# A change to a kernel

A Trainium2 kernel in raw Bass. Each change is traced through the code before it is run; then its result is given, and at the end why.

## The inputs

From the reference program:

~~~python
kernel_name = 'mk_audio_tower_d1_tok_audfeat512_r4_60b278'
~~~

The reference program's inputs, by name, type and shape:

~~~text
x: float32 [64, 750, 2]
L0_tok_W: float32 [256, 128]
L0_tok_b: float32 [128]
L0_tok_gamma: float32 [128]
L0_tok_beta: float32 [128]
L0_attn_W_ih: float32 [512, 128]
L0_attn_W_hh: float32 [512, 128]
L0_attn_b_ih: float32 [512]
L0_attn_b_hh: float32 [512]
L0_ffn_gw1: float32 [128, 64]
L0_ffn_gb1: float32 [64]
L0_ffn_gw2: float32 [64, 8]
L0_ffn_gb2: float32 [8]
L0_ffn_we1: float32 [8, 128, 256]
L0_ffn_be1: float32 [8, 256]
L0_ffn_we2: float32 [8, 256, 128]
L0_ffn_be2: float32 [8, 128]
~~~

## The kernel

This version passes the check below. Parts that the changes do not touch are left out, as marked.

~~~python
from contextlib import ExitStack
import concourse.bass as bass
from concourse import mybir
F32 = mybir.dt.float32
F16 = mybir.dt.float16
U32 = mybir.dt.uint32
ALU = mybir.AluOpType
ACT = mybir.ActivationFunctionType
AX = mybir.AxisListType
P = 128
D = 128
B = 64
STRIDE = 128
PATCHES = 10
CHUNKS = PATCHES + 1
TILES = PATCHES * B // P
NE = 8
HC = 2
G4 = 4
TOK_EPS = 1e-3
LN_EPS = 1e-5
GH = 64
W1 = GH + NE * HC * P
PARTS = 4
PART_ENDS = [0] + [GH + (k + 1) * (W1 - GH) // PARTS for k in range(PARTS)]
HALF1 = PART_ENDS[PARTS // 2]
A_X, A_W = 0, 3 * B
A_COLS = A_W + 2 * D
C_ID, C_BE1, C_IOTA, C_GB1, C_GW2, C_BIH, C_BHH, C_WIH = 0, 128, 144, 152, 153, 161, 165, 169
C_COLS = C_WIH + G4 * D
X_WHH = (CHUNKS - 3) * B
X_COLS = X_WHH + G4 * D
R_BE2, R_TOKB, R_LSTMB = 0, 128, 256
R_COLS = R_LSTMB + G4 * D
EXP1 = float(1 << 23)
HH_TO, HH_BACK = 203 * EXP1, 51 * EXP1
# ... lines 37 to 39 left out
LOADS = ["first", "rows", "affine", "cols", "xrest", "we1a", "we1b", "we2a", "we2b"]
FRONT = (
# ... lines 42 to 46 left out
PER_TILE = (
# ... lines 48 to 51 left out
    + ["hs_turned", "h_added", "ln_stats", "ln_mean", "ln_var", "ln_rstd", "xf_ready", "xf_turned", "xf_hi", "xf_lo"]
    + ["z_done", "z_ready", "logits_done", "top_found", "top_index", "neg_max", "tanh_logits",
       "one_minus", "one_minus_inv", "exps", "exp_sum", "exp_sum_inv", "gap", "gap_tanh", "weight1", "weight2",
       "index_f", "part1", "part2", "comb", "comb_turned", "combT_ready", "bias_done", "acc_begun"]
    + [f"mm1_{e}" for e in range(NE)] + [f"gelu_{e}" for e in range(NE)]
    + [f"mm2_{e}" for e in range(NE)] + [f"acc_{e}" for e in range(NE)]
)
def audio_tower(nc, first, rows, affine, cols, xrest, we1, we2, out):
    with ExitStack() as ctx:
        def sb(name, shape, dt=F32):
            return ctx.enter_context(nc.sbuf_tensor(name, shape, dt))
        def bank(name):
            return ctx.enter_context(nc.psum_tensor(name, [P, 512], F32))
        def sem(name):
            return ctx.enter_context(nc.semaphore(name))
# ... lines 67 to 75 left out
        we1_hi = sb("we1_hi", [P, W1], F16)
        we1_lo = sb("we1_lo", [P, W1], F16)
# ... lines 78 to 87 left out
        res = sb("res", [P, TILES, D])
# ... lines 89 to 95 left out
        xg = sb("xg", [P, TILES, 2, G4, B])
        bias = sb("bias", [P, G4])
        cell = [sb(f"cell{p}", [P, 5, B]) for p in (0, 1)]
        pre = sb("pre", [P, G4, B])
        fi = sb("fi", [P, 2, B])
        tanhc = sb("tanhc", [P, B])
        h2 = sb("h2", [P, 2, B])
        h_hi = sb("h_hi", [P, 2, B], F16)
        h_lo = sb("h_lo", [P, 2, B], F16)
        lnbn = sb("lnbn", [P, 6])
        lnmv = sb("lnmv", [P, 2])
        lnve = sb("lnve", [P, 1])
        lnrs = sb("lnrs", [P, 1])
        xf = sb("xf", [P, D])
        xf_hi = sb("xf_hi", [P, P], F16)
        xf_lo = sb("xf_lo", [P, P], F16)
        zT = sb("zT", [GH + 1, P])
        top = sb("top", [P, NE])
        top_i = sb("top_i", [P, NE], U32)
        top_f = sb("top_f", [P, 2])
        nmax = sb("nmax", [P, 1])
        th = sb("th", [P, NE])
        den = sb("den", [P, NE])
        rden = sb("rden", [P, NE])
        ex = sb("ex", [P, NE])
        esum = sb("esum", [P, 1])
        rsum = sb("rsum", [P, 1])
# ... lines 123 to 125 left out
        tw2 = sb("tw2", [P, 1])
        cp1 = sb("cp1", [P, NE])
        cp2 = sb("cp2", [P, NE])
        comb = sb("comb", [P, NE])
        combT = sb("combT", [NE, P])
        hidT = [sb(f"hidT{k}", [P, HC, P]) for k in range(4)]
        hid_ps = [bank("hid0"), bank("hid1")]
        y_ps = [bank("y0"), bank("y1")]
        gate_ps = bank("gate_ps")
        turn_ps = bank("turn_ps")
        lg_ps = bank("lg_ps")
        cb_ps = bank("cb_ps")
# ... lines 138 to 140 left out
        F = {n: sem(f"f_{n}") for n in FRONT}
        S = {n: sem(n) for n in PER_TILE}
        stored = sem("stored")
        ident = cols_sb[:, C_ID:C_ID + P]
        iota = cols_sb[:, C_IOTA:C_IOTA + NE]
# ... lines 146 to 148 left out
        up_w1 = scale_w1[:, 1:2].bitcast(F32)
# ... lines 150 to 152 left out
        def by_gate(ps, g):
            return ps[:].rearrange("q (s g b) -> q g s b", s=2, g=G4)[:, g]
# ... lines 155 to 174 left out
        def _(pool):
# ... lines 176 to 182 left out
            def rstd_of(t, ln):
                pool.wait_ge(S[f"ve_{ln}"], t + 1)
                nc.gpsimd.tensor_tensor(rstd[:, t:t + 1], ve[:, t:t + 1], neg_half[:], ALU.pow
                                        ).then_inc(S[f"rstd_{ln}"], 1)
            def ln_rstd(t):
                pool.wait_ge(S["ln_var"], t + 1)
                nc.gpsimd.tensor_tensor(lnrs[:], lnve[:], neg_half[:, 0:1], ALU.pow).then_inc(S["ln_rstd"], 1)
            def add_bias(t):
                pool.wait_ge(S["xg"], t + 1)
                nc.gpsimd.tensor_tensor(xg[:, t], xg[:, t], bias[:].unsqueeze(1).unsqueeze(3).to_broadcast([P, 2, G4, B]),
                                        ALU.add).then_inc(S["biased"], 1)
            rstd_of(0, "a")
            rstd_of(0, "b")
            pool.wait_ge(load["cols"], 16)
            nc.gpsimd.tensor_tensor(bias[:], cols_sb[:, C_BIH:C_BIH + G4], cols_sb[:, C_BHH:C_BHH + G4], ALU.add
                                    ).then_inc(F["bias_sum"], 1)
            pool.wait_ge(F["bias_sum"], 1)
            nc.gpsimd.tensor_scalar(bias[:, 1:], bias[:, 1:], 0.5, None, ALU.mult).then_inc(F["bias_half"], 1)
            pool.wait_ge(F["bias_half"], 1)
            for t, ln in ((1, "a"), (1, "b"), (2, "a"), (2, "b"), (3, "a")):
                rstd_of(t, ln)
            ln_rstd(0)
            rstd_of(3, "b")
            rstd_of(4, "a")
            rstd_of(4, "b")
            add_bias(2)
            add_bias(3)
            add_bias(4)
            for t in range(1, TILES):
                ln_rstd(t)
        @block.tensor
        def _(pe):
            def chunks(t, k):
                c = (2 * t + k) * B
                return first_sb[:, c:c + 2 * B] if c < 2 * B else xrest_sb[:, c - 3 * B:c - B]
# ... lines 218 to 228 left out
            def warm(n):
                for _ in range(n):
                    pe.matmul(lg_ps[:, 384:512], idle[:], idle[:], start=True, stop=True)
# ... lines 232 to 235 left out
            def turn_xn(t):
                pe.wait_ge(S["xn"], t + 1)
                if t >= 1:
                    pe.wait_ge(S["xnT"], t)
                pe.transpose(turn_ps[:, 0:P], xn[:, t, :], ident).then_inc(S["turned"], 1)
            def gate_inputs(t):
                pe.wait_ge(S["xnT"], t + 1)
                for g in range(G4):
                    mm = pe.matmul(by_gate(pre_ps[t], g), wih_sb[:, g * D:(g + 1) * D], xnT[:, t, :],
                                   start=t >= 2 and g == 0, stop=True, skip_group_check=True)
                mm.then_inc(S["pre"], 1)
# ... lines 247 to 258 left out
            def turn_h(t):
                pe.wait_ge(S["h_ready1"], t + 1)
                if t >= 1:
                    pe.wait_ge(S["xf_lo"], t)
                pe.transpose(turn_ps[:, 0:P], h2[:].rearrange("q s b -> q (s b)"), ident).then_inc(S["hs_turned"], 1)
            def turn_xf(t):
                pe.wait_ge(S["xf_ready"], t + 1)
                pe.transpose(turn_ps[:, P:2 * P], xf[:], ident).then_inc(S["xf_turned"], 1)
            def three(dst, c0, c1):
                pe.matmul(dst, we1_hi[:, c0:c1], xf_hi[:], start=True, stop=False)
                pe.matmul(dst, we1_hi[:, c0:c1], xf_lo[:], start=False, stop=False)
                return pe.matmul(dst, we1_lo[:, c0:c1], xf_hi[:], start=False, stop=True)
            def split_part(k):
                pe.wait_ge(F["w1_hi"], k + 1)
                pe.wait_ge(F["w1_lo"], k + 1)
            def gate_hidden(t):
                pe.wait_ge(S["xf_hi"], t + 1)
                pe.wait_ge(S["xf_lo"], t + 1)
                if t == 0:
                    split_part(0)
                if t >= 1:
                    pe.wait_ge(S["top_index"], t)
                three(lg_ps[0:GH, 0:P], 0, GH).then_inc(S["z_done"], 1)
            def gate_logits(t):
                pe.wait_ge(S["z_ready"], t + 1)
                pe.matmul(lg_ps[:, P:P + NE], zT[:], cols_sb[0:GH + 1, C_GW2:C_GW2 + NE], start=True, stop=True
                          ).then_inc(S["logits_done"], 1)
            def turn_comb(t):
                pe.wait_ge(S["comb"], t + 1)
                if t >= 1:
                    pe.wait_ge(S["acc_begun"], t)
                pe.transpose(cb_ps[0:NE, 0:P], comb[:], ident).then_inc(S["comb_turned"], 1)
            def expert_bias(t):
                pe.wait_ge(S["combT_ready"], t + 1)
                pe.matmul(cb_ps[:, P:2 * P], combT[:], rows_sb[:, R_BE2:R_BE2 + D], start=True, stop=True
                          ).then_inc(S["bias_done"], 1)
            def mm1(t, e):
                if e >= 2:
                    pe.wait_ge(S[f"gelu_{e - 2}"], t + 1)
                elif t >= 1:
                    pe.wait_ge(S[f"gelu_{NE - 2 + e}"], t)
                if t == 0 and e % 2 == 0:
                    split_part(e // 2)
                for j in range(HC):
                    c = GH + (HC * e + j) * P
                    mm = three(hid_ps[e % 2][:, j * P:(j + 1) * P], c, c + P)
                mm.then_inc(S[f"mm1_{e}"], 1)
            def mm2(t, e):
                pe.wait_ge(S[f"gelu_{e}"], t + 1)
                if e % 2 == 0 and e >= 4:
                    pe.wait_ge(S[f"acc_{e - 3}"], t + 1)
                elif e % 2 == 0 and t >= 1:
                    pe.wait_ge(S[f"acc_{NE - 3 + e}"], t)
                for j in range(HC):
                    mm = pe.matmul(y_ps[e // 2 % 2][:, (e % 2) * D:(e % 2 + 1) * D], hidT[e % 4][:, j, :],
                                   we2_sb[:, e, j, :], start=j == 0, stop=j == 1)
                mm.then_inc(S[f"mm2_{e}"], 1)
# ... lines 316 to 348 left out
            gate_inputs(2)
            warm(WARM[4])
            pe.wait_ge(S["xnT"], 3)
            turn_h(0)
            recur(1, 0)
            warm(WARM[5])
            turn_xf(0)
            warm(WARM[6])
            for n in ("we2a", "we2b"):
                pe.wait_ge(load[n], 16)
            def tile(t, lstm, begin_next):
                gate_hidden(t)
                mm1(t, 0)
                mm1(t, 1)
                if t == 0:
                    turn_xn(3)
                    gate_inputs(3)
                gate_logits(t)
                mm2(t, 0)
                mm1(t, 2)
                mm2(t, 1)
                if lstm:
                    recur(t + 1, 1)
                mm1(t, 3)
                if t == 0:
                    turn_xn(4)
                    gate_inputs(4)
                    pe.wait_ge(S["xg"], 4)
                mm2(t, 2)
                mm1(t, 4)
                if t == 0:
                    pe.wait_ge(S["xg"], 5)
                turn_comb(t)
                mm2(t, 3)
                mm1(t, 5)
                expert_bias(t)
                mm2(t, 4)
                if lstm:
                    turn_h(t + 1)
                mm1(t, 6)
                mm2(t, 5)
                mm1(t, 7)
                mm2(t, 6)
                if begin_next:
                    recur(t + 2, 0)
                mm2(t, 7)
                if lstm:
                    turn_xf(t + 1)
            for t in range(TILES):
                tile(t, t < TILES - 1, t < TILES - 2)
        @block.scalar
        def _(act):
            act.wait_ge(F["neg_half"], 1)
            nc.scalar.activation(tgap[:], neg_half[:], ACT.Gelu).then_inc(F["table"], 1)
            def xnT_copy(t):
                act.wait_ge(S["turned"], t + 1)
                nc.scalar.copy(xnT[:, t, :], turn_ps[:, 0:P]).then_inc(S["xnT"], 1)
            def xg_copy(t):
                act.wait_ge(S["pre"], t + 1)
                nc.scalar.copy(xg[:, t].rearrange("q s g b -> q (s g b)"), pre_ps[t][:]).then_inc(S["xg"], 1)
            def gates(t, p, src, ready, n):
                act.wait_ge(ready, n)
                if t >= 1 or p == 1:
                    act.wait_ge(S[f"h_ready{1 - p}"], t + p)
                nc.scalar.activation(cell[p][:, 1:5, :], src, ACT.Tanh).then_inc(S[f"gates_ready{p}"], 1)
            def tanh_cell(t, p):
                act.wait_ge(S[f"cell_ready{p}"], t + 1)
                if t >= 1 or p == 1:
                    act.wait_ge(S[f"h_ready{1 - p}"], t + p)
                nc.scalar.activation(tanhc[:], cell[1 - p][:, 0, :], ACT.Tanh, scale=0.5
                                     ).then_inc(S[f"tanhc_ready{p}"], 1)
# ... lines 420 to 436 left out
            def w1_high(k):
                c0, c1 = PART_ENDS[k:k + 2]
                if k == 0:
                    act.wait_ge(F["w1_scale"], 1)
                nc.scalar.activation(we1_hi[:, c0:c1], we1_sb[:, c0:c1], ACT.Copy, scale=down_w1
                                     ).then_inc(F["w1_hi"], 1)
# ... lines 443 to 454 left out
            w1_high(1)
            def xf_high(t):
                act.wait_ge(S["xf_turned"], t + 1)
                if t >= 1:
                    act.wait_ge(S[f"mm1_{NE - 1}"], t)
                nc.scalar.activation(xf_hi[:], turn_ps[:, P:2 * P], ACT.Copy, scale=up_w1).then_inc(S["xf_hi"], 1)
            def gelu(t, e):
                act.wait_ge(S[f"mm1_{e}"], t + 1)
                if e >= 4:
                    act.wait_ge(S[f"mm2_{e - 4}"], t + 1)
                elif t >= 1:
                    act.wait_ge(S[f"mm2_{e + 4}"], t)
                for j in range(HC):
                    c = C_BE1 + HC * e + j
                    a = nc.scalar.activation(hidT[e % 4][:, j, :], hid_ps[e % 2][:, j * P:(j + 1) * P], ACT.Gelu,
                                             bias=cols_sb[:, c:c + 1], scale=W1_BACK)
                a.then_inc(S[f"gelu_{e}"], 1)
            def z(t):
                act.wait_ge(S["z_done"], t + 1)
                if t >= 1:
                    act.wait_ge(S["logits_done"], t)
                nc.scalar.activation(zT[0:GH, :], lg_ps[0:GH, 0:P], ACT.Relu, bias=cols_sb[0:GH, C_GB1:C_GB1 + 1],
                                     scale=W1_BACK).then_inc(S["z_ready"], 1)
            def tanh_logits(t):
                act.wait_ge(S["neg_max"], t + 1)
                nc.scalar.activation(th[:], top[:], ACT.Tanh, bias=nmax[:], scale=0.5).then_inc(S["tanh_logits"], 1)
            def tanh_gap(t):
                act.wait_ge(S["gap"], t + 1)
                nc.scalar.activation(tgap[:], ngap[:], ACT.Tanh, scale=-0.5).then_inc(S["gap_tanh"], 1)
            def combT_copy(t):
                act.wait_ge(S["comb_turned"], t + 1)
                if t >= 1:
                    act.wait_ge(S["bias_done"], t)
                nc.scalar.copy(combT[:], cb_ps[0:NE, 0:P]).then_inc(S["combT_ready"], 1)
            def tile(t, lstm):
                if lstm:
                    gates(t + 1, 0, pre[:], S["pre_ready0"], t + 1)
                z(t)
                if lstm:
                    tanh_cell(t + 1, 0)
                gelu(t, 0)
                gelu(t, 1)
                if t == 0:
                    xnT_copy(3)
                    xg_copy(3)
                tanh_logits(t)
                gelu(t, 2)
                tanh_gap(t)
                if lstm:
                    gates(t + 1, 1, pre[:], S["pre_ready1"], t + 2)
                gelu(t, 3)
                if lstm:
                    tanh_cell(t + 1, 1)
                if t == 0:
                    xnT_copy(4)
                    xg_copy(4)
                gelu(t, 4)
                combT_copy(t)
                gelu(t, 5)
                gelu(t, 6)
                gelu(t, 7)
                if lstm:
                    xf_high(t + 1)
            xf_high(0)
            w1_high(2)
            w1_high(3)
            for t in range(TILES):
                tile(t, t < TILES - 1)
        @block.vector
        def _(dve):
            def once(ins, name):
                ins.then_inc(F[name], 1)
                dve.wait_ge(F[name], 1)
            def step(ins, name, t):
                ins.then_inc(S[name], 1)
                dve.wait_ge(S[name], t + 1)
            def centre_scale(dst, src, mean, rs):
                return nc.vector.tensor_scalar(dst, src, mean, rs, ALU.subtract, ALU.mult)
            def cell_update(t, p):
                dve.wait_ge(S[f"gates_ready{p}"], t + 1)
                step(nc.vector.scalar_tensor_tensor(fi[:], cell[p][:, 2:4, :], 1.0, cell[p][:, 0:2, :],
                                                    ALU.add, ALU.mult), f"fi_ready{p}", t)
                nc.vector.scalar_tensor_tensor(cell[1 - p][:, 0, :], fi[:, 0, :], 0.5, fi[:, 1, :],
                                               ALU.mult, ALU.add).then_inc(S[f"cell_ready{p}"], 1)
            def hidden(t, p):
                dve.wait_ge(S[f"tanhc_ready{p}"], t + 1)
                if t >= 1:
                    dve.wait_ge(S[f"rec_done{1 - p}"], t)
                    dve.wait_ge(S["hs_turned"], t)
                o = cell[p][:, 4, :]
                nc.vector.scalar_tensor_tensor(h_hi[:, p, :], o, 1.0, tanhc[:], ALU.add, ALU.mult
                                               ).then_inc(S[f"h_hi{p}"], 1)
                nc.vector.scalar_tensor_tensor(h2[:, p, :], o, 1.0, tanhc[:], ALU.add, ALU.mult
                                               ).then_inc(S[f"h_ready{p}"], 1)
                dve.wait_ge(S[f"h_hi{p}"], t + 1)
                dve.wait_ge(S[f"h_ready{p}"], t + 1)
                nc.vector.tensor_tensor(h_lo[:, p, :], h2[:, p, :], h_hi[:, p, :], ALU.subtract
                                        ).then_inc(S[f"h_lo{p}"], 1)
            def add_pre(t, p):
                if t >= 2 and p == 0:
                    dve.wait_ge(S["biased"], t - 1)
# ... lines 556 to 585 left out
                    named(nc.vector.scalar_tensor_tensor(row, centred[:, t, :], rs, beta, ALU.mult, ALU.add), "res")
# ... lines 587 to 598 left out
            def fronts(*stages):
                for t, stage in stages:
                    front(t, stage)
# ... lines 602 to 615 left out
            last.then_inc(F["hh_lo"], 1)
            fronts((1, 7))
            dve.wait_ge(F["cell_zero"], 1)
            cell_update(0, 0)
            fronts((2, 3))
            hidden(0, 0)
            fronts((2, 4), (2, 5), (2, 6))
# ... lines 623 to 630 left out
            for k, (sign, bits) in enumerate(((-1.0, (127 + W1_UP) * EXP1), (1.0, 127 * EXP1))):
                last = nc.vector.tensor_scalar(scale_w1[:, k:k + 1], v_w1[:, 2:3], sign, bits, ALU.mult, ALU.add)
            once(last, "w1_scale")
            cell_update(0, 1)
            fronts((3, 1), (3, 2))
            hidden(0, 1)
            def w1_low(k):
                c0, c1 = PART_ENDS[k:k + 2]
                dve.wait_ge(F["w1_hi"], k + 1)
                nc.vector.scalar_tensor_tensor(we1_lo[:, c0:c1], we1_sb[:, c0:c1], down_w1, we1_hi[:, c0:c1],
                                               ALU.mult, ALU.subtract).then_inc(F["w1_lo"], 1)
            def ln_first(t):
                dve.wait_ge(S["hs_turned"], t + 1)
                step(nc.vector.scalar_tensor_tensor(res[:, t, :], turn_ps[:, 0:P], 0.5, res[:, t, :],
                                                    ALU.mult, ALU.add), "h_added", t)
                step(nc.vector.bn_stats(lnbn[:], res[:, t, :]), "ln_stats", t)
                step(nc.vector.bn_aggr(lnmv[:], lnbn[:]), "ln_mean", t)
                nc.vector.tensor_scalar(lnve[:], lnmv[:, 1:2], LN_EPS, None, ALU.add).then_inc(S["ln_var"], 1)
            def ln_last(t):
                dve.wait_ge(S["ln_rstd"], t + 1)
                if t >= 1:
                    dve.wait_ge(S["xf_turned"], t)
                centre_scale(xf[:], res[:, t, :], lnmv[:, 0:1], lnrs[:]).then_inc(S["xf_ready"], 1)
            def xf_low(t):
                dve.wait_ge(S["xf_hi"], t + 1)
                nc.vector.scalar_tensor_tensor(xf_lo[:], turn_ps[:, P:2 * P], up_w1, xf_hi[:], ALU.mult, ALU.subtract
                                               ).then_inc(S["xf_lo"], 1)
            def top_two(t):
                dve.wait_ge(S["logits_done"], t + 1)
                step(nc.vector.max(top[:], lg_ps[:, P:P + NE]), "top_found", t)
                nc.vector.tensor_scalar(nmax[:], top[:, 0:1], -0.5, None, ALU.mult).then_inc(S["neg_max"], 1)
                nc.vector.max_index(top_i[:], top[:], lg_ps[:, P:P + NE]).then_inc(S["top_index"], 1)
            def softmax_gap(t):
                dve.wait_ge(S["tanh_logits"], t + 1)
                step(nc.vector.tensor_scalar(den[:], th[:], -1.0, 1.0, ALU.mult, ALU.add), "one_minus", t)
                step(nc.vector.reciprocal(rden[:], den[:]), "one_minus_inv", t)
                step(nc.vector.scalar_tensor_tensor(ex[:], th[:], 1.0, rden[:], ALU.add, ALU.mult), "exps", t)
                step(nc.vector.tensor_reduce(esum[:], ex[:], AX.X, ALU.add), "exp_sum", t)
                step(nc.vector.reciprocal(rsum[:], esum[:]), "exp_sum_inv", t)
                nc.vector.scalar_tensor_tensor(ngap[:], ex[:, 1:2], -1.0, rsum[:], ALU.add, ALU.mult
                                               ).then_inc(S["gap"], 1)
                dve.wait_ge(S["top_index"], t + 1)
                nc.vector.tensor_copy(top_f[:], top_i[:, 0:2]).then_inc(S["index_f"], 1)
            def combine_weights(t):
                dve.wait_ge(S["gap_tanh"], t + 1)
                nc.vector.tensor_scalar(tw1[:], tgap[:], 0.5, 0.5, ALU.mult, ALU.add).then_inc(S["weight1"], 1)
                nc.vector.tensor_scalar(tw2[:], tgap[:], -0.5, 0.5, ALU.mult, ALU.add).then_inc(S["weight2"], 1)
                dve.wait_ge(S["weight1"], t + 1)
                dve.wait_ge(S["index_f"], t + 1)
                nc.vector.tensor_scalar(cp1[:], iota, top_f[:, 0:1], tw1[:], ALU.is_equal, ALU.mult
                                        ).then_inc(S["part1"], 1)
                dve.wait_ge(S["weight2"], t + 1)
                step(nc.vector.tensor_scalar(cp2[:], iota, top_f[:, 1:2], tw2[:], ALU.is_equal, ALU.mult),
                     "part2", t)
                dve.wait_ge(S["part1"], t + 1)
                if t >= 1:
                    dve.wait_ge(S[f"acc_{NE - 1}"], t)
                step(nc.vector.tensor_tensor(comb[:], cp1[:], cp2[:], ALU.add), "comb", t)
            def acc_begin(t):
                dve.wait_ge(S["bias_done"], t + 1)
                step(nc.vector.tensor_tensor(res[:, t, :], res[:, t, :], cb_ps[:, P:2 * P], ALU.add),
                     "acc_begun", t)
            def accumulate(t, b):
                dve.wait_ge(S[f"mm2_{2 * b + 1}"], t + 1)
                for e in (2 * b, 2 * b + 1):
                    step(nc.vector.scalar_tensor_tensor(res[:, t, :], y_ps[b % 2][:, (e % 2) * D:(e % 2 + 1) * D],
                                                        comb[:, e:e + 1], res[:, t, :], ALU.mult, ALU.add),
                         f"acc_{e}", t)
            def tile(t, lstm, begin_next):
                if t >= 1:
                    xf_low(t)
                if lstm:
                    cell_update(t + 1, 0)
                    hidden(t + 1, 0)
                top_two(t)
                softmax_gap(t)
                if lstm:
                    add_pre(t + 1, 1)
                combine_weights(t)
                if lstm:
                    cell_update(t + 1, 1)
                    hidden(t + 1, 1)
                acc_begin(t)
                accumulate(t, 0)
                accumulate(t, 1)
                if lstm:
                    ln_first(t + 1)
                accumulate(t, 2)
                if lstm:
                    ln_last(t + 1)
                if begin_next:
                    add_pre(t + 2, 0)
                accumulate(t, 3)
            ln_first(0)
            w1_low(0)
            ln_last(0)
            add_pre(1, 0)
            w1_low(1)
            xf_low(0)
            fronts((3, 3), (3, 4), (4, 0), (3, 5), (4, 1), (3, 6), (4, 2), (3, 7), (4, 3), (4, 4), (4, 5))
            w1_low(2)
            fronts((4, 6))
            w1_low(3)
            fronts((4, 7))
            for t in range(TILES):
                tile(t, t < TILES - 1, t < TILES - 2)
WARM = (24, 20, 10, 10, 10, 10, 10)
def kernel(x, L0_tok_W, L0_tok_b, L0_tok_gamma, L0_tok_beta, L0_attn_W_ih, L0_attn_W_hh, L0_attn_b_ih,
           L0_attn_b_hh, L0_ffn_gw1, L0_ffn_gb1, L0_ffn_gw2, L0_ffn_gb2, L0_ffn_we1, L0_ffn_be1, L0_ffn_we2,
# ... lines 740 to 778 left out
    args = [nc.dram_tensor(n, a.shape, F32, kind="ExternalInput").ap() for n, a in arrays.items()]
    out = nc.dram_tensor("out", (B, PATCHES, D), F32, kind="ExternalOutput").ap()
# ... lines 781 to 784 left out
~~~

## The check

Each version is built for the chip and then run in the instruction-level simulator with its race detector on. The run must end, and the outputs must be finite and agree with the reference within bounds. A version can fail by a data race, a semaphore race, a deadlock, NaN or inf, wrong values, a read of memory that it has not written, or a refusal by the build. The simulator fills memory that was never written with NaN and refuses most reads of bytes that still belong to an earlier tile.

## Change 1, to the kernel above

~~~diff
--- before.py
+++ after.py
@@ -52,7 +52,7 @@
     + ["hs_turned", "h_added", "ln_stats", "ln_mean", "ln_var", "ln_rstd", "xf_ready", "xf_turned", "xf_hi", "xf_lo"]
     + ["z_done", "z_ready", "logits_done", "top_found", "top_index", "neg_max", "tanh_logits",
        "one_minus", "one_minus_inv", "exps", "exp_sum", "exp_sum_inv", "gap", "gap_tanh", "weight1", "weight2",
-       "index_f", "part1", "part2", "comb", "comb_turned", "combT_ready", "bias_done", "acc_begun"]
+       "index_f", "part1", "part2", "comb", "comb_turned", "combT_ready", "bias_done", "bias_added"]
     + [f"mm1_{e}" for e in range(NE)] + [f"gelu_{e}" for e in range(NE)]
     + [f"mm2_{e}" for e in range(NE)] + [f"acc_{e}" for e in range(NE)]
 )
@@ -107,8 +107,8 @@
         lnve = sb("lnve", [P, 1])
         lnrs = sb("lnrs", [P, 1])
         xf = sb("xf", [P, D])
-        xf_hi = sb("xf_hi", [P, P], F16)
-        xf_lo = sb("xf_lo", [P, P], F16)
+        xf_hi = sb("xf_hi", [P, 2, P], F16)
+        xf_lo = sb("xf_lo", [P, 2, P], F16)
         zT = sb("zT", [GH + 1, P])
         top = sb("top", [P, NE])
         top_i = sb("top_i", [P, NE], U32)
@@ -126,7 +126,7 @@
         tw2 = sb("tw2", [P, 1])
         cp1 = sb("cp1", [P, NE])
         cp2 = sb("cp2", [P, NE])
-        comb = sb("comb", [P, NE])
+        comb = sb("comb", [P, 2, NE])
         combT = sb("combT", [NE, P])
         hidT = [sb(f"hidT{k}", [P, HC, P]) for k in range(4)]
         hid_ps = [bank("hid0"), bank("hid1")]
@@ -191,6 +191,13 @@
                 pool.wait_ge(S["xg"], t + 1)
                 nc.gpsimd.tensor_tensor(xg[:, t], xg[:, t], bias[:].unsqueeze(1).unsqueeze(3).to_broadcast([P, 2, G4, B]),
                                         ALU.add).then_inc(S["biased"], 1)
+            def hidden_low(t, p):
+                pool.wait_ge(S[f"h_hi{p}"], t + 1)
+                pool.wait_ge(S[f"h_ready{p}"], t + 1)
+                if t >= 1:
+                    pool.wait_ge(S[f"rec_done{1 - p}"], t)
+                nc.gpsimd.tensor_tensor(h_lo[:, p, :], h2[:, p, :], h_hi[:, p, :], ALU.subtract
+                                        ).then_inc(S[f"h_lo{p}"], 1)
             rstd_of(0, "a")
             rstd_of(0, "b")
             pool.wait_ge(load["cols"], 16)
@@ -199,17 +206,28 @@
             pool.wait_ge(F["bias_sum"], 1)
             nc.gpsimd.tensor_scalar(bias[:, 1:], bias[:, 1:], 0.5, None, ALU.mult).then_inc(F["bias_half"], 1)
             pool.wait_ge(F["bias_half"], 1)
-            for t, ln in ((1, "a"), (1, "b"), (2, "a"), (2, "b"), (3, "a")):
-                rstd_of(t, ln)
+            rstd_of(1, "a")
+            rstd_of(1, "b")
+            rstd_of(2, "a")
+            hidden_low(0, 0)
+            rstd_of(2, "b")
+            rstd_of(3, "a")
+            hidden_low(0, 1)
             ln_rstd(0)
+            hidden_low(1, 0)
             rstd_of(3, "b")
             rstd_of(4, "a")
+            add_bias(2)
+            hidden_low(1, 1)
             rstd_of(4, "b")
-            add_bias(2)
-            add_bias(3)
-            add_bias(4)
-            for t in range(1, TILES):
-                ln_rstd(t)
+            for t in range(TILES - 1):
+                if t < 2:
+                    add_bias(3 + t)
+                if t + 2 < TILES:
+                    hidden_low(t + 2, 0)
+                ln_rstd(t + 1)
+                if t + 2 < TILES:
+                    hidden_low(t + 2, 1)
         @block.tensor
         def _(pe):
             def chunks(t, k):
@@ -264,10 +282,10 @@
             def turn_xf(t):
                 pe.wait_ge(S["xf_ready"], t + 1)
                 pe.transpose(turn_ps[:, P:2 * P], xf[:], ident).then_inc(S["xf_turned"], 1)
-            def three(dst, c0, c1):
-                pe.matmul(dst, we1_hi[:, c0:c1], xf_hi[:], start=True, stop=False)
-                pe.matmul(dst, we1_hi[:, c0:c1], xf_lo[:], start=False, stop=False)
-                return pe.matmul(dst, we1_lo[:, c0:c1], xf_hi[:], start=False, stop=True)
+            def three(dst, c0, c1, t):
+                pe.matmul(dst, we1_hi[:, c0:c1], xf_hi[:, t % 2], start=True, stop=False)
+                pe.matmul(dst, we1_hi[:, c0:c1], xf_lo[:, t % 2], start=False, stop=False)
+                return pe.matmul(dst, we1_lo[:, c0:c1], xf_hi[:, t % 2], start=False, stop=True)
             def split_part(k):
                 pe.wait_ge(F["w1_hi"], k + 1)
                 pe.wait_ge(F["w1_lo"], k + 1)
@@ -278,7 +296,7 @@
                     split_part(0)
                 if t >= 1:
                     pe.wait_ge(S["top_index"], t)
-                three(lg_ps[0:GH, 0:P], 0, GH).then_inc(S["z_done"], 1)
+                three(lg_ps[0:GH, 0:P], 0, GH, t).then_inc(S["z_done"], 1)
             def gate_logits(t):
                 pe.wait_ge(S["z_ready"], t + 1)
                 pe.matmul(lg_ps[:, P:P + NE], zT[:], cols_sb[0:GH + 1, C_GW2:C_GW2 + NE], start=True, stop=True
@@ -286,8 +304,8 @@
             def turn_comb(t):
                 pe.wait_ge(S["comb"], t + 1)
                 if t >= 1:
-                    pe.wait_ge(S["acc_begun"], t)
-                pe.transpose(cb_ps[0:NE, 0:P], comb[:], ident).then_inc(S["comb_turned"], 1)
+                    pe.wait_ge(S["bias_added"], t)
+                pe.transpose(cb_ps[0:NE, 0:P], comb[:, t % 2], ident).then_inc(S["comb_turned"], 1)
             def expert_bias(t):
                 pe.wait_ge(S["combT_ready"], t + 1)
                 pe.matmul(cb_ps[:, P:2 * P], combT[:], rows_sb[:, R_BE2:R_BE2 + D], start=True, stop=True
@@ -301,7 +319,7 @@
                     split_part(e // 2)
                 for j in range(HC):
                     c = GH + (HC * e + j) * P
-                    mm = three(hid_ps[e % 2][:, j * P:(j + 1) * P], c, c + P)
+                    mm = three(hid_ps[e % 2][:, j * P:(j + 1) * P], c, c + P, t)
                 mm.then_inc(S[f"mm1_{e}"], 1)
             def mm2(t, e):
                 pe.wait_ge(S[f"gelu_{e}"], t + 1)
@@ -349,53 +367,56 @@
             gate_inputs(2)
             warm(WARM[4])
             pe.wait_ge(S["xnT"], 3)
+            recur(1, 0)
             turn_h(0)
-            recur(1, 0)
             warm(WARM[5])
             turn_xf(0)
+            recur(1, 1)
+            gate_hidden(0)
+            turn_xn(3)
+            gate_inputs(3)
+            gate_logits(0)
+            turn_xn(4)
+            gate_inputs(4)
             warm(WARM[6])
             for n in ("we2a", "we2b"):
                 pe.wait_ge(load[n], 16)
-            def tile(t, lstm, begin_next):
-                gate_hidden(t)
+            pe.wait_ge(S["xg"], 3)
+            def iteration(t):
+                if t + 2 < TILES:
+                    recur(t + 2, 0)
+                if t + 1 < TILES:
+                    turn_h(t + 1)
                 mm1(t, 0)
                 mm1(t, 1)
-                if t == 0:
-                    turn_xn(3)
-                    gate_inputs(3)
-                gate_logits(t)
                 mm2(t, 0)
                 mm1(t, 2)
                 mm2(t, 1)
-                if lstm:
-                    recur(t + 1, 1)
                 mm1(t, 3)
                 if t == 0:
-                    turn_xn(4)
-                    gate_inputs(4)
-                    pe.wait_ge(S["xg"], 4)
+                    pe.wait_ge(S["xg"], TILES)
+                turn_comb(t)
+                if t + 2 < TILES:
+                    recur(t + 2, 1)
                 mm2(t, 2)
+                if t + 1 < TILES:
+                    turn_xf(t + 1)
                 mm1(t, 4)
-                if t == 0:
-                    pe.wait_ge(S["xg"], 5)
-                turn_comb(t)
+                expert_bias(t)
                 mm2(t, 3)
+                if t + 1 < TILES:
+                    gate_hidden(t + 1)
                 mm1(t, 5)
-                expert_bias(t)
                 mm2(t, 4)
-                if lstm:
-                    turn_h(t + 1)
+                if t + 1 < TILES:
+                    gate_logits(t + 1)
                 mm1(t, 6)
                 mm2(t, 5)
                 mm1(t, 7)
                 mm2(t, 6)
-                if begin_next:
-                    recur(t + 2, 0)
                 mm2(t, 7)
-                if lstm:
-                    turn_xf(t + 1)
             for t in range(TILES):
-                tile(t, t < TILES - 1, t < TILES - 2)
+                iteration(t)
         @block.scalar
         def _(act):
             act.wait_ge(F["neg_half"], 1)
@@ -455,9 +476,9 @@
             w1_high(1)
             def xf_high(t):
                 act.wait_ge(S["xf_turned"], t + 1)
-                if t >= 1:
-                    act.wait_ge(S[f"mm1_{NE - 1}"], t)
-                nc.scalar.activation(xf_hi[:], turn_ps[:, P:2 * P], ACT.Copy, scale=up_w1).then_inc(S["xf_hi"], 1)
+                if t >= 2:
+                    act.wait_ge(S[f"mm1_{NE - 1}"], t - 1)
+                nc.scalar.activation(xf_hi[:, t % 2], turn_ps[:, P:2 * P], ACT.Copy, scale=up_w1).then_inc(S["xf_hi"], 1)
             def gelu(t, e):
                 act.wait_ge(S[f"mm1_{e}"], t + 1)
                 if e >= 4:
@@ -486,40 +507,50 @@
                 if t >= 1:
                     act.wait_ge(S["bias_done"], t)
                 nc.scalar.copy(combT[:], cb_ps[0:NE, 0:P]).then_inc(S["combT_ready"], 1)
-            def tile(t, lstm):
-                if lstm:
-                    gates(t + 1, 0, pre[:], S["pre_ready0"], t + 1)
-                z(t)
-                if lstm:
-                    tanh_cell(t + 1, 0)
+            gates(1, 0, pre[:], S["pre_ready0"], 1)
+            w1_high(2)
+            tanh_cell(1, 0)
+            w1_high(3)
+            xf_high(0)
+            gates(1, 1, pre[:], S["pre_ready1"], 2)
+            z(0)
+            xnT_copy(3)
+            tanh_cell(1, 1)
+            xg_copy(3)
+            xnT_copy(4)
+            xg_copy(4)
+            tanh_logits(0)
+            def iteration(t):
+                lstm, after = t + 2 < TILES, t + 1 < TILES
+                if lstm:
+                    gates(t + 2, 0, pre[:], S["pre_ready0"], t + 2)
                 gelu(t, 0)
                 gelu(t, 1)
+                if lstm:
+                    tanh_cell(t + 2, 0)
+                gelu(t, 2)
                 if t == 0:
-                    xnT_copy(3)
-                    xg_copy(3)
-                tanh_logits(t)
-                gelu(t, 2)
-                tanh_gap(t)
-                if lstm:
-                    gates(t + 1, 1, pre[:], S["pre_ready1"], t + 2)
+                    tanh_gap(0)
                 gelu(t, 3)
-                if lstm:
-                    tanh_cell(t + 1, 1)
-                if t == 0:
-                    xnT_copy(4)
-                    xg_copy(4)
+                combT_copy(t)
+                if lstm:
+                    gates(t + 2, 1, pre[:], S["pre_ready1"], t + 3)
+                if after:
+                    xf_high(t + 1)
                 gelu(t, 4)
-                combT_copy(t)
+                if lstm:
+                    tanh_cell(t + 2, 1)
+                if after:
+                    z(t + 1)
                 gelu(t, 5)
                 gelu(t, 6)
+                if after:
+                    tanh_logits(t + 1)
                 gelu(t, 7)
-                if lstm:
-                    xf_high(t + 1)
-            xf_high(0)
-            w1_high(2)
-            w1_high(3)
+                if after:
+                    tanh_gap(t + 1)
             for t in range(TILES):
-                tile(t, t < TILES - 1)
+                iteration(t)
         @block.vector
         def _(dve):
             def once(ins, name):
@@ -530,26 +561,25 @@
                 dve.wait_ge(S[name], t + 1)
             def centre_scale(dst, src, mean, rs):
                 return nc.vector.tensor_scalar(dst, src, mean, rs, ALU.subtract, ALU.mult)
-            def cell_update(t, p):
+            def forget_input(t, p):
                 dve.wait_ge(S[f"gates_ready{p}"], t + 1)
-                step(nc.vector.scalar_tensor_tensor(fi[:], cell[p][:, 2:4, :], 1.0, cell[p][:, 0:2, :],
-                                                    ALU.add, ALU.mult), f"fi_ready{p}", t)
+                nc.vector.scalar_tensor_tensor(fi[:], cell[p][:, 2:4, :], 1.0, cell[p][:, 0:2, :],
+                                               ALU.add, ALU.mult).then_inc(S[f"fi_ready{p}"], 1)
+            def new_cell(t, p):
+                dve.wait_ge(S[f"fi_ready{p}"], t + 1)
                 nc.vector.scalar_tensor_tensor(cell[1 - p][:, 0, :], fi[:, 0, :], 0.5, fi[:, 1, :],
                                                ALU.mult, ALU.add).then_inc(S[f"cell_ready{p}"], 1)
             def hidden(t, p):
                 dve.wait_ge(S[f"tanhc_ready{p}"], t + 1)
                 if t >= 1:
                     dve.wait_ge(S[f"rec_done{1 - p}"], t)
+                    dve.wait_ge(S[f"h_lo{p}"], t)
                     dve.wait_ge(S["hs_turned"], t)
                 o = cell[p][:, 4, :]
                 nc.vector.scalar_tensor_tensor(h_hi[:, p, :], o, 1.0, tanhc[:], ALU.add, ALU.mult
                                                ).then_inc(S[f"h_hi{p}"], 1)
                 nc.vector.scalar_tensor_tensor(h2[:, p, :], o, 1.0, tanhc[:], ALU.add, ALU.mult
                                                ).then_inc(S[f"h_ready{p}"], 1)
-                dve.wait_ge(S[f"h_hi{p}"], t + 1)
-                dve.wait_ge(S[f"h_ready{p}"], t + 1)
-                nc.vector.tensor_tensor(h_lo[:, p, :], h2[:, p, :], h_hi[:, p, :], ALU.subtract
-                                        ).then_inc(S[f"h_lo{p}"], 1)
             def add_pre(t, p):
                 if t >= 2 and p == 0:
                     dve.wait_ge(S["biased"], t - 1)
@@ -616,7 +646,8 @@
             last.then_inc(F["hh_lo"], 1)
             fronts((1, 7))
             dve.wait_ge(F["cell_zero"], 1)
-            cell_update(0, 0)
+            forget_input(0, 0)
+            new_cell(0, 0)
             fronts((2, 3))
             hidden(0, 0)
             fronts((2, 4), (2, 5), (2, 6))
@@ -631,7 +662,8 @@
             for k, (sign, bits) in enumerate(((-1.0, (127 + W1_UP) * EXP1), (1.0, 127 * EXP1))):
                 last = nc.vector.tensor_scalar(scale_w1[:, k:k + 1], v_w1[:, 2:3], sign, bits, ALU.mult, ALU.add)
             once(last, "w1_scale")
-            cell_update(0, 1)
+            forget_input(0, 1)
+            new_cell(0, 1)
             fronts((3, 1), (3, 2))
             hidden(0, 1)
             def w1_low(k):
@@ -639,101 +671,182 @@
                 dve.wait_ge(F["w1_hi"], k + 1)
                 nc.vector.scalar_tensor_tensor(we1_lo[:, c0:c1], we1_sb[:, c0:c1], down_w1, we1_hi[:, c0:c1],
                                                ALU.mult, ALU.subtract).then_inc(F["w1_lo"], 1)
-            def ln_first(t):
+            def add_h(t):
                 dve.wait_ge(S["hs_turned"], t + 1)
-                step(nc.vector.scalar_tensor_tensor(res[:, t, :], turn_ps[:, 0:P], 0.5, res[:, t, :],
-                                                    ALU.mult, ALU.add), "h_added", t)
-                step(nc.vector.bn_stats(lnbn[:], res[:, t, :]), "ln_stats", t)
-                step(nc.vector.bn_aggr(lnmv[:], lnbn[:]), "ln_mean", t)
+                nc.vector.scalar_tensor_tensor(res[:, t, :], turn_ps[:, 0:P], 0.5, res[:, t, :], ALU.mult, ALU.add
+                                               ).then_inc(S["h_added"], 1)
+            def ln_moments(t):
+                dve.wait_ge(S["h_added"], t + 1)
+                nc.vector.bn_stats(lnbn[:], res[:, t, :]).then_inc(S["ln_stats"], 1)
+            def ln_mean(t):
+                dve.wait_ge(S["ln_stats"], t + 1)
+                nc.vector.bn_aggr(lnmv[:], lnbn[:]).then_inc(S["ln_mean"], 1)
+            def ln_var(t):
+                dve.wait_ge(S["ln_mean"], t + 1)
                 nc.vector.tensor_scalar(lnve[:], lnmv[:, 1:2], LN_EPS, None, ALU.add).then_inc(S["ln_var"], 1)
-            def ln_last(t):
+            def ln_out(t):
                 dve.wait_ge(S["ln_rstd"], t + 1)
                 if t >= 1:
                     dve.wait_ge(S["xf_turned"], t)
                 centre_scale(xf[:], res[:, t, :], lnmv[:, 0:1], lnrs[:]).then_inc(S["xf_ready"], 1)
             def xf_low(t):
                 dve.wait_ge(S["xf_hi"], t + 1)
-                nc.vector.scalar_tensor_tensor(xf_lo[:], turn_ps[:, P:2 * P], up_w1, xf_hi[:], ALU.mult, ALU.subtract
-                                               ).then_inc(S["xf_lo"], 1)
-            def top_two(t):
+                if t >= 2:
+                    dve.wait_ge(S[f"mm1_{NE - 1}"], t - 1)
+                nc.vector.scalar_tensor_tensor(xf_lo[:, t % 2], turn_ps[:, P:2 * P], up_w1, xf_hi[:, t % 2],
+                                               ALU.mult, ALU.subtract).then_inc(S["xf_lo"], 1)
+            def top_sort(t):
                 dve.wait_ge(S["logits_done"], t + 1)
-                step(nc.vector.max(top[:], lg_ps[:, P:P + NE]), "top_found", t)
+                nc.vector.max(top[:], lg_ps[:, P:P + NE]).then_inc(S["top_found"], 1)
+            def top_where(t):
+                dve.wait_ge(S["top_found"], t + 1)
                 nc.vector.tensor_scalar(nmax[:], top[:, 0:1], -0.5, None, ALU.mult).then_inc(S["neg_max"], 1)
                 nc.vector.max_index(top_i[:], top[:], lg_ps[:, P:P + NE]).then_inc(S["top_index"], 1)
-            def softmax_gap(t):
+            def softmax_1(t):
                 dve.wait_ge(S["tanh_logits"], t + 1)
-                step(nc.vector.tensor_scalar(den[:], th[:], -1.0, 1.0, ALU.mult, ALU.add), "one_minus", t)
-                step(nc.vector.reciprocal(rden[:], den[:]), "one_minus_inv", t)
-                step(nc.vector.scalar_tensor_tensor(ex[:], th[:], 1.0, rden[:], ALU.add, ALU.mult), "exps", t)
-                step(nc.vector.tensor_reduce(esum[:], ex[:], AX.X, ALU.add), "exp_sum", t)
-                step(nc.vector.reciprocal(rsum[:], esum[:]), "exp_sum_inv", t)
+                nc.vector.tensor_scalar(den[:], th[:], -1.0, 1.0, ALU.mult, ALU.add).then_inc(S["one_minus"], 1)
+            def softmax_2(t):
+                dve.wait_ge(S["one_minus"], t + 1)
+                nc.vector.reciprocal(rden[:], den[:]).then_inc(S["one_minus_inv"], 1)
+            def softmax_3(t):
+                dve.wait_ge(S["one_minus_inv"], t + 1)
+                nc.vector.scalar_tensor_tensor(ex[:], th[:], 1.0, rden[:], ALU.add, ALU.mult).then_inc(S["exps"], 1)
+            def softmax_4(t):
+                dve.wait_ge(S["exps"], t + 1)
+                nc.vector.tensor_reduce(esum[:], ex[:], AX.X, ALU.add).then_inc(S["exp_sum"], 1)
+            def softmax_5(t):
+                dve.wait_ge(S["exp_sum"], t + 1)
+                nc.vector.reciprocal(rsum[:], esum[:]).then_inc(S["exp_sum_inv"], 1)
+            def softmax_6(t):
+                dve.wait_ge(S["exp_sum_inv"], t + 1)
                 nc.vector.scalar_tensor_tensor(ngap[:], ex[:, 1:2], -1.0, rsum[:], ALU.add, ALU.mult
                                                ).then_inc(S["gap"], 1)
                 dve.wait_ge(S["top_index"], t + 1)
                 nc.vector.tensor_copy(top_f[:], top_i[:, 0:2]).then_inc(S["index_f"], 1)
-            def combine_weights(t):
+            def combine_1(t):
                 dve.wait_ge(S["gap_tanh"], t + 1)
                 nc.vector.tensor_scalar(tw1[:], tgap[:], 0.5, 0.5, ALU.mult, ALU.add).then_inc(S["weight1"], 1)
                 nc.vector.tensor_scalar(tw2[:], tgap[:], -0.5, 0.5, ALU.mult, ALU.add).then_inc(S["weight2"], 1)
+            def combine_2(t):
+                dve.wait_ge(S["index_f"], t + 1)
                 dve.wait_ge(S["weight1"], t + 1)
-                dve.wait_ge(S["index_f"], t + 1)
                 nc.vector.tensor_scalar(cp1[:], iota, top_f[:, 0:1], tw1[:], ALU.is_equal, ALU.mult
                                         ).then_inc(S["part1"], 1)
                 dve.wait_ge(S["weight2"], t + 1)
-                step(nc.vector.tensor_scalar(cp2[:], iota, top_f[:, 1:2], tw2[:], ALU.is_equal, ALU.mult),
-                     "part2", t)
+                nc.vector.tensor_scalar(cp2[:], iota, top_f[:, 1:2], tw2[:], ALU.is_equal, ALU.mult
+                                        ).then_inc(S["part2"], 1)
+            def combine_3(t):
                 dve.wait_ge(S["part1"], t + 1)
-                if t >= 1:
-                    dve.wait_ge(S[f"acc_{NE - 1}"], t)
-                step(nc.vector.tensor_tensor(comb[:], cp1[:], cp2[:], ALU.add), "comb", t)
-            def acc_begin(t):
+                dve.wait_ge(S["part2"], t + 1)
+                if t >= 2:
+                    dve.wait_ge(S[f"acc_{NE - 1}"], t - 1)
+                    dve.wait_ge(S["comb_turned"], t - 1)
+                nc.vector.tensor_tensor(comb[:, t % 2], cp1[:], cp2[:], ALU.add).then_inc(S["comb"], 1)
+            def add_bias(t):
                 dve.wait_ge(S["bias_done"], t + 1)
-                step(nc.vector.tensor_tensor(res[:, t, :], res[:, t, :], cb_ps[:, P:2 * P], ALU.add),
-                     "acc_begun", t)
-            def accumulate(t, b):
-                dve.wait_ge(S[f"mm2_{2 * b + 1}"], t + 1)
-                for e in (2 * b, 2 * b + 1):
-                    step(nc.vector.scalar_tensor_tensor(res[:, t, :], y_ps[b % 2][:, (e % 2) * D:(e % 2 + 1) * D],
-                                                        comb[:, e:e + 1], res[:, t, :], ALU.mult, ALU.add),
-                         f"acc_{e}", t)
-            def tile(t, lstm, begin_next):
-                if t >= 1:
-                    xf_low(t)
-                if lstm:
-                    cell_update(t + 1, 0)
-                    hidden(t + 1, 0)
-                top_two(t)
-                softmax_gap(t)
-                if lstm:
-                    add_pre(t + 1, 1)
-                combine_weights(t)
-                if lstm:
-                    cell_update(t + 1, 1)
-                    hidden(t + 1, 1)
-                acc_begin(t)
+                dve.wait_ge(S["acc_2"], t + 1)
+                nc.vector.tensor_tensor(res[:, t, :], res[:, t, :], cb_ps[:, P:2 * P], ALU.add
+                                        ).then_inc(S["bias_added"], 1)
+            def accumulate(t, e):
+                dve.wait_ge(S[f"mm2_{e | 1}"], t + 1)
+                if e == 3:
+                    dve.wait_ge(S["bias_added"], t + 1)
+                elif e >= 1:
+                    dve.wait_ge(S[f"acc_{e - 1}"], t + 1)
+                else:
+                    dve.wait_ge(S["comb"], t + 1)
+                nc.vector.scalar_tensor_tensor(res[:, t, :], y_ps[e // 2 % 2][:, (e % 2) * D:(e % 2 + 1) * D],
+                                               comb[:, t % 2, e:e + 1], res[:, t, :], ALU.mult, ALU.add
+                                               ).then_inc(S[f"acc_{e}"], 1)
+            add_pre(1, 0)
+            add_h(0)
+            fronts((3, 3))
+            ln_moments(0)
+            fronts((3, 4))
+            ln_mean(0)
+            forget_input(1, 0)
+            ln_var(0)
+            new_cell(1, 0)
+            w1_low(0)
+            ln_out(0)
+            hidden(1, 0)
+            fronts((3, 5), (4, 0), (3, 6), (4, 1))
+            w1_low(1)
+            fronts((4, 2))
+            xf_low(0)
+            add_pre(1, 1)
+            fronts((3, 7), (4, 3))
+            w1_low(2)
+            forget_input(1, 1)
+            fronts((4, 4))
+            new_cell(1, 1)
+            fronts((4, 5), (4, 6))
+            hidden(1, 1)
+            top_sort(0)
+            w1_low(3)
+            top_where(0)
+            fronts((4, 7))
+            for softmax in (softmax_1, softmax_2, softmax_3, softmax_4, softmax_5, softmax_6):
+                softmax(0)
+            def iteration(t):
+                lstm, after = t + 2 < TILES, t + 1 < TILES
+                if lstm:
+                    add_pre(t + 2, 0)
+                if t == 0:
+                    combine_1(0)
+                    combine_2(0)
+                    combine_3(0)
+                if after:
+                    add_h(t + 1)
+                    ln_moments(t + 1)
+                if lstm:
+                    forget_input(t + 2, 0)
+                if after:
+                    ln_mean(t + 1)
+                if lstm:
+                    new_cell(t + 2, 0)
+                if after:
+                    ln_var(t + 1)
+                if lstm:
+                    hidden(t + 2, 0)
                 accumulate(t, 0)
+                if after:
+                    ln_out(t + 1)
                 accumulate(t, 1)
                 if lstm:
-                    ln_first(t + 1)
+                    add_pre(t + 2, 1)
                 accumulate(t, 2)
-                if lstm:
-                    ln_last(t + 1)
-                if begin_next:
-                    add_pre(t + 2, 0)
+                if after:
+                    xf_low(t + 1)
+                if lstm:
+                    forget_input(t + 2, 1)
+                add_bias(t)
+                if lstm:
+                    new_cell(t + 2, 1)
                 accumulate(t, 3)
-            ln_first(0)
-            w1_low(0)
-            ln_last(0)
-            add_pre(1, 0)
-            w1_low(1)
-            xf_low(0)
-            fronts((3, 3), (3, 4), (4, 0), (3, 5), (4, 1), (3, 6), (4, 2), (3, 7), (4, 3), (4, 4), (4, 5))
-            w1_low(2)
-            fronts((4, 6))
-            w1_low(3)
-            fronts((4, 7))
+                if lstm:
+                    hidden(t + 2, 1)
+                accumulate(t, 4)
+                if after:
+                    top_sort(t + 1)
+                accumulate(t, 5)
+                if after:
+                    top_where(t + 1)
+                    softmax_1(t + 1)
+                    softmax_2(t + 1)
+                accumulate(t, 6)
+                if after:
+                    softmax_3(t + 1)
+                    softmax_4(t + 1)
+                    softmax_5(t + 1)
+                accumulate(t, 7)
+                if after:
+                    softmax_6(t + 1)
+                    combine_1(t + 1)
+                    combine_2(t + 1)
+                    combine_3(t + 1)
             for t in range(TILES):
-                tile(t, t < TILES - 1, t < TILES - 2)
+                iteration(t)
 WARM = (24, 20, 10, 10, 10, 10, 10)
 def kernel(x, L0_tok_W, L0_tok_b, L0_tok_gamma, L0_tok_beta, L0_attn_W_ih, L0_attn_W_hh, L0_attn_b_ih,
            L0_attn_b_hh, L0_ffn_gw1, L0_ffn_gb1, L0_ffn_gw2, L0_ffn_gb2, L0_ffn_we1, L0_ffn_be1, L0_ffn_we2,
~~~

### Trace

1. The hunks in order.
- Semaphore `acc_begun` becomes `bias_added`.
- `xf_hi`, `xf_lo` become [P, 2, P] F16 and `comb` [P, 2, NE], indexed by `t % 2`.
- Pool gains `hidden_low` (writes `h_lo`); its queue is reordered.
- PE: `three` takes `t`; `turn_comb` waits `bias_added`; the prologue absorbs `recur(1, 1)` and `gate_hidden(0)`; `tile` becomes `iteration`.
- ACT: `xf_high` takes a slot and waits one tile later; the prologue and loop are reordered.
- DVE: `cell_update`, `ln_first`, `top_two`, `softmax_gap`, `combine_weights`, `accumulate` are split and `acc_begin` becomes `add_bias`; self-waits move to the consumer; the bias add moves between `acc_2` and `acc_3`.

2. Space and names. Growth is 256 B + 256 B + 32 B per partition, small. `S["bias_added"]` is made from `PER_TILE`. `xf_hi[:, t % 2]` is [P, P] contiguous; `comb[:, t % 2, e:e + 1]` is [P, 1]. `hidden_low` reads `h2` F32 and `h_hi` F16 and writes F16 in SBUF, with no PSUM operand. Nothing illegal is seen.

3. `h_lo` across engines. Is the write at t behind the readers of t-1? Pool waits `h_hi{p}`, `h_ready{p}` >= t+1 and `rec_done{1 - p}` >= t. The DVE rewrite of `h_hi`/`h2` waits `dve.wait_ge(S[f"h_lo{p}"], t)`, so the Pool read of the previous step closes first. `recur` is left out; the old code needed the same `h_lo` semaphore for PE. For tile t+1, `h_lo0` is overwritten after `rec_done1` >= t+1, the same count DVE used formerly. Closed as far as printed.

4. The `xf` slots. `xf_high(2)` overwrites slot 0, last read by `mm1(0, 7)`; the wait is `mm1_7 >= 1`. `gate_hidden(0)` lies ahead of it on PE and matmuls complete in order. `xf_low(2)` waits the same. `turn_ps[:, P:2P]` readers: `turn_xf(t+1)` overwrites the region read by `xf_high(t)` and `xf_low(t)`. `turn_xf(t)` waits only `xf_ready`. Before `turn_xf(1)` PE ran `gate_hidden(0)`, which waits `xf_hi >= 1` and `xf_lo >= 1`. For t+1 = 2, `gate_hidden(1)` in iteration 0 precedes `turn_xf(2)` in iteration 1. Closed.

5. The whole bank `turn_ps`, because a PE write and an engine read in one bank and quadrant collide. Users in the printed lines: `turn_xn`, `turn_h`, `turn_xf` on PE; `xnT_copy`, `xf_high` on ACT; `add_h`, `xf_low` on DVE.
- `turn_h(0)` after `recur(1, 0)`, with `xnT >= 3` waited. Fine.
- `turn_xf(0)` waits `xf_ready >= 1`, which follows `h_added(0)`. Fine.
- `xf_high(0)` and `xf_low(0)`: `xf_low` waits `xf_hi >= 1`. Fine.
- `turn_xn(3)` comes after `gate_hidden(0)`, which waited `xf_lo >= 1`; it waits `xnT >= 3`. Fine.
- `turn_xn(4)` waits `xnT >= 4`.
- `turn_h(1)` in iteration 0 writes cols 0:P while `xnT_copy(4)` reads; `gate_inputs(4)` waits `xnT >= 5`. Its own wait `xf_lo >= 1` holds.
- `turn_xf(1)` waits `xf_ready >= 2`, behind `add_h(1)`. `turn_h(2)` waits `xf_lo >= 2`. Closed.

6. `lg_ps`. `warm` writes cols 384:512 of the same bank. After `gate_logits(0)`, `warm(WARM[6])` runs ten matmuls with only `turn_xn(4)` and `gate_inputs(4)` before it. Meanwhile DVE reads `lg_ps[:, P:P + NE]` in `top_sort(0)` and `top_where(0)` after `logits_done >= 1`. Is there a wait on PE between? The order is `gate_logits(0)`, `turn_xn(4)`, `gate_inputs(4)`, `warm(WARM[6])`. `turn_xn(4)` waits `xn >= 5` and `xnT >= 4`; `gate_inputs(4)` waits `xnT >= 5`. `xn >= 5` must come from DVE's front work for tile 4. DVE prints `top_sort(0)`, `w1_low(3)`, `top_where(0)`, `fronts((4, 7))`. The stage that increments `xn` is in `front`, left out.

7. Which stage makes `xn(4)`? The printed stages run 0 to 7, and the `res` write `row, centred[:, t, :], rs, beta` is one of them. If stage 7 ends with `xn`, `top_where(0)` is before it in DVE order, though `max_index` carries only `top_index`. If `xn` came at stage 5 or 6, PE could reach `warm` as DVE reads `lg_ps`. In the old code `gate_hidden(t)` waited `top_index >= t`, and no `warm` followed `gate_logits`, so that hazard is new.

8. Deadlock test on the same span. PE `gate_logits(0)` needs `z_ready`, ACT `z(0)`, which follows `gates(1, 1)`, needing `pre_ready1 >= 2` from `add_pre(1, 1)`, needing `recur(1, 1)`, which PE issues before `gate_hidden(0)`. `recur(1, 1)` needs h of (1, 0): `hidden(1, 0)` precedes `xf_low(0)` on DVE and waits `hs_turned >= 1`, from `turn_h(0)`. It also needs `h_lo0 >= 2`: Pool's `hidden_low(1, 0)` follows `ln_rstd(0)`, which needs only `ln_var(0)`. `rec_done1 >= 1` is from `recur(0, 1)`. `hidden(1, 0)` needs `tanhc`, from `tanh_cell(1, 0)` behind `w1_high(2)`. No cycle.
- `turn_xn(3)` needs `xn >= 4`: fronts (3, 3) to (3, 7), where the last precedes `w1_low(2)`. `xnT_copy(3)` follows `z(0)`, needing `z_done` only. `tanh_cell(1, 1)` comes before `xg_copy(3)` and `xnT_copy(4)`, and needs `new_cell(1, 1)` only.
- `gate_inputs(3)` waits `xnT >= 4`. `gate_logits(0)` needs `z(0)`. `top_sort(0)` precedes `fronts((4, 7))`, while `turn_xn(4)` follows `gate_logits(0)` on PE. `hidden(1, 1)` needs `tanh_cell(1, 1)`. No cycle.
- Pool: `rstd_of(4, "b")` follows `add_bias(2)` (`xg >= 3`) and `hidden_low(1, 1)`, which needs `hidden(1, 1)`. On DVE, fronts (4, 5), (4, 6) precede `hidden(1, 1)`. If stage 5 or 6 needs `rstd_b` of tile 4, DVE waits on Pool, Pool on `h_hi1 >= 2`, and DVE's `hidden(1, 1)` is behind: a cycle.

9. Which stage needs `rstd_b`? Other rows bound it. `rstd_of(3, "b")` in new Pool order follows `hidden_low(1, 0)`, hence `hidden(1, 0)`; DVE runs (3, 3) and (3, 4) before that and (3, 5) after. `rstd_of(2, "b")` follows `hidden_low(0, 0)`; DVE runs (2, 3) before `hidden(0, 0)` and (2, 4) after. `rstd_of(3, "a")` also precedes `hidden_low(0, 1)`, and DVE runs (3, 1), (3, 2) before `hidden(0, 1)`. This places the `b` consumer at 5 or later or is neutral; with 8 stages and two norms, stage 7 plausibly consumes it (`xn`). The old Pool order gives no hint, as it has no DVE wait in it. The printed lines do not settle stages 5 and 6 against 7. The author's placement of `fronts((4, 7))` after everything suggests 7 alone consumes `rstd_b`, which would also put `xn` in stage 7 and close step 7's order on DVE issue, with the FIFO queue.

10. Correction to step 7: in-order DVE issue is not completion, but `xn(4)` is a later DVE instruction than `max_index(0)`, and the queue is strict FIFO; a later instruction held by its own semaphore wait closes further. Whether the detector accepts it turns on DVE completion order.

11. Loop registers. `top` in `top_sort(t + 1)` overwrites `top` read by ACT `tanh_logits(t)`: DVE waited `tanh_logits` in `softmax_1(t)`. `th` rewritten by `tanh_logits(1)` needs `neg_max(1)`, issued after `softmax_3(0)` and `combine_3(0)`; DVE order with `exp_sum_inv` waits in between closes it. `tgap` is written by `tanh_gap(1)` after `gap(1)`, well after `combine_2(0)`. `nmax` likewise. `fi`: `forget_input(t+2, 0)` follows `new_cell` and `hidden`, which waits `tanhc`, behind `cell_ready`. `lnmv` in `ln_mean(1)` follows `ln_out(0)`, with `xf_turned` implied by `hs_turned(1)`.

12. `comb` and banks. `combine_3(2)` waits `acc_7 >= 1`, `comb_turned >= 1`. `cb_ps`: `turn_comb(t)` waits `bias_added >= t`; `expert_bias` waits `combT_ready`; `combT_copy(t)` waits `bias_done >= t`. `accumulate(0, 0)` waits `mm2_1`, `comb`. `accumulate(t, 2)` needs `acc_1`, and `mm2(t, 4)` waits `acc_1`; `mm2(t, 6)` waits `acc_3`, which needs `bias_added`, after `expert_bias(t)`, ahead on PE. `mm2(t, 0)` waits `acc_5 >= t`, `mm2(t, 2)` `acc_7 >= t`: right.
- `lg_ps` in the loop: `gate_hidden(t+1)` waits `top_index >= t+1`; `z` then `gate_logits` through `z_ready`. `res` chains by `acc_e`.

13. Cycles in iteration 0. PE `recur(2, 0)` needs `hidden(1, 1)`; `turn_h(1)` needs `h_ready1 >= 2`. DVE `hidden(2, 0)` needs `hs_turned >= 2`, ahead on PE. ACT `gates(2, 0)` first, then gelus; `tanh_cell(2, 0)` after `gelu(0, 1)`. PE `recur(2, 1)` after `turn_comb(0)` needs `hidden(2, 0)`. `xf_high(1)` needs `turn_xf(1)`, after `mm2(0, 2)`, with `gelu(0, 2)` earlier. `gelu(0, 4)` follows `xf_high(1)`; PE `mm1(0, 4)` follows `turn_xf(1)`. `gate_logits(1)` needs `z(1)`, before `gelu(0, 5)`. No cycle. At t = 4 all guarded calls drop.

14. Weighing. Every printed chain closes. The riskiest new access is `xf_hi[:, t % 2]`, closed by `act.wait_ge(S[f"mm1_{NE - 1}"], t - 1)`. Two places rest on `front`'s stages: the `rstd_b` cycle and the `warm(WARM[6])` writes to `lg_ps` while DVE reads. The forecast is a pass, with a PSUM race second.

Verdict before the run: it passes the check (chance of passing: 66 in 100).

### Result

The version deadlocked.

~~~text
DeadlockException: Deadlock detected!
simulate(): machine quiescent with 42 timeline(s) still parked — deadlock:
  core 0 I-1066: parked on SemWait { wait: SyncWait { sync_type: semaphore, id: 154, ant_name: Some("cell_ready0"), wait_mode: sem_ge_imm, wait_value: Some(3), wait_reg: None }, receive_overhead_ns: 4 }
  core 0 I-133: parked on SemWait { wait: SyncWait { sync_type: semaphore, id: 156, ant_name: Some("h_hi0"), wait_mode: sem_ge_imm, wait_value: Some(3), wait_reg: None }, receive_overhead_ns: 8 }
  core 0 I-1513: parked on SemWait { wait: SyncWait { sync_type: semaphore, id: 191, ant_name: Some("gap_tanh"), wait_mode: sem_ge_imm, wait_value: Some(1), wait_reg: None }, receive_overhead_ns: 7 }
  core 0 I-454: parked on SemWait { wait: SyncWait { sync_type: semaphore, id: 197, ant_name: Some("comb"), wait_mode: sem_ge_imm, wait_value: Some(1), wait_reg: None }, receive_overhead_ns: 29 }
[cut]
~~~

## Trying a fix

The message, which is cut, shows four parked queues. ACT waits `cell_ready0` >= 3 in `tanh_cell(2, 0)`; DVE waits `gap_tanh` >= 1 in `combine_1(0)`. In iteration 0, ACT now issues `tanh_cell(2, 0)` before `gelu(0, 2)` and `tanh_gap(0)`, while DVE issues `combine_1(0)` before `new_cell(2, 0)`. Each queue waits for what the other holds behind its wait. PE's `comb` >= 1 in `turn_comb(0)` and Pool's `h_hi0` >= 3 in `hidden_low(2, 0)` follow from that. The change set it off by placing the guarded `tanh_gap(0)` after `tanh_cell(t + 2, 0)`. A repair has to put `tanh_gap(0)` ahead of that call. Its input needs only `softmax_6(0)` from DVE's prologue, so moving this one call keeps the new DVE order. Later tiles issue `tanh_gap(t + 1)` at the previous iteration's end, so they lack the slip.

~~~diff
--- before.py
+++ after.py
@@ -527,9 +527,9 @@
                 gelu(t, 0)
                 gelu(t, 1)
+                if t == 0:
+                    tanh_gap(0)
                 if lstm:
                     tanh_cell(t + 2, 0)
                 gelu(t, 2)
-                if t == 0:
-                    tanh_gap(0)
                 gelu(t, 3)
                 combT_copy(t)
~~~

`tanh_gap(0)` now waits only for `gap` >= 1, which DVE raises before its loop. That frees `combine_1(0)`, then `new_cell(2, 0)`, then `tanh_cell(2, 0)`. The same instructions run, so no semaphore total or space changes. Followed through iteration 0 and into iteration 1, the printed waits show no second cycle. The remaining risk is a race in the loop that the deadlock hid, in left-out `recur` or `add_pre` lines or in a PSUM bank. Chance of passing: 85 in 100.

The patched version passed the check.

The pass confirms that the deadlock is gone and that the check finds no other fault in this version, which was not run on a chip. The patch cures the fault: it reorders one call, adds no wait and keeps the change's DVE order. It gives up only ACT's issuing `tanh_cell(2, 0)` and `gelu(0, 2)` ahead of `tanh_gap(0)`. The end of ACT's prologue, after `tanh_logits(0)`, would serve too by the printed waits. The try's sentence that a repair has to put `tanh_gap(0)` ahead of `tanh_cell(2, 0)` is too strict: moving the three `combine` calls of tile 0 behind `new_cell(2, 0)` on DVE would also break this cycle, at the price of the change's DVE order (not run).

## Why change 1 failed

The deciding rule comes from the code's waits plus the Trainium skill's PSUM page, which calls the ScalarE and VectorE queues strict FIFO: a call behind a parked wait cannot supply another queue. ACT's order alone was not new. The first kernel also put `tanh_cell(t + 1, 0)` before `tanh_gap(t)`, but DVE ran `cell_update(t + 1, 0)` before `combine_weights(t)`. The skill's page on debugging hangs lists unsatisfiable waits as a cause of hangs, so a chip would hang too (not run).

The trace in hindsight. Step 13 went wrong. It checked `hidden(2, 0)` only against `hs_turned >= 2`, then wrote "No cycle". It placed `tanh_cell(2, 0)` "after `gelu(0, 1)`" but never asked what its `cell_ready0` wait needs, nor visited `combine_1(0)` in the DVE loop head or the guarded `tanh_gap(0)` on ACT. Step 11 treated `tgap` only as a buffer overwrite. Step 14's "Every printed chain closes" repeats the error, since all the lines of this cycle are printed.

Step 9 was also wrong that the old Pool order has no DVE wait in it: `ln_rstd(0)` there waits for `ln_var`, which DVE raises, ahead of `rstd_of(3, "b")`. Step 8 wrote that `tanh_cell(1, 1)` needs `new_cell(1, 1)` only; it also waits `h_ready0` >= 2 from `hidden(1, 0)`, which is earlier on DVE, so no cycle comes of it. The two doubts that step 14 left, the Pool cycle over `rstd_b` and `warm(WARM[6])` against `lg_ps`, rest on `front`. The patched version keeps both places and passed the check, which settles nothing about the chip.

To carry over. When a change reorders work in or between in-order queues, write out each queue's issue order, with any peeled part and the first trip, and, for each semaphore wait, check that the instruction supplying it is not queued behind an instruction that waits, directly or through another queue, on the waiter. Calls guarded by `t == 0` need this separately.
